# A change to a kernel

A Trainium2 kernel in raw Bass. Each change is traced through the code before it is run; then its result is given, and at the end why.

## The inputs

From the reference program:

~~~python
kernel_name = 'mk_adj_ffn_d4_adj_r2_01db31'
~~~

The reference program's inputs, by name, type and shape:

~~~text
x: float32 [2048, 128]
adj: int32 [2048, 2048]
L0_gnn_W: float32 [128, 128]
L0_gnn_a: float32 [256, 1]
L0_ffn_Wg: float32 [128, 8]
L0_ffn_bg: float32 [8]
L0_ffn_W1: float32 [8, 128, 256]
L0_ffn_b1: float32 [8, 256]
L0_ffn_W2: float32 [8, 256, 128]
L0_ffn_b2: float32 [8, 128]
L1_gnn_W: float32 [128, 128]
L1_gnn_a: float32 [256]
L1_ffn_W_in: float32 [128, 644]
L1_ffn_conv_w: float32 [384, 4]
L1_ffn_conv_b: float32 [384]
L1_ffn_dt_bias: float32 [4]
L1_ffn_A_log: float32 [4]
L1_ffn_D: float32 [4]
L1_ffn_norm_w: float32 [256]
L1_ffn_W_out: float32 [256, 128]
L1_ffn_W_lin: float32 [128, 128]
L1_ffn_b_lin: float32 [128]
L2_gnn_weight: float32 [256, 128]
L2_gnn_bias: float32 [128]
L2_ffn_Wg: float32 [8, 128]
L2_ffn_bg: float32 [8]
L2_ffn_W1: float32 [8, 512, 128]
L2_ffn_b1: float32 [8, 512]
L2_ffn_W2: float32 [8, 128, 512]
L2_ffn_b2: float32 [8, 128]
L3_gnn_W: float32 [128, 128]
L3_gnn_a: float32 [256, 1]
L3_gnn_wtrans: float32 [256, 128]
L3_ffn_W_fx: float32 [512, 128]
L3_ffn_b_fx: float32 [512]
L3_ffn_W_x: float32 [512, 128]
L3_ffn_b_x: float32 [512]
L3_ffn_W_slice: float32 [64, 64]
L3_ffn_b_slice: float32 [64]
L3_ffn_temperature: float32 [1, 8, 1, 1]
L3_ffn_hy_in_w: float32 [1168, 512]
L3_ffn_hy_conv_w: float32 [640, 3]
L3_ffn_hy_conv_b: float32 [640]
L3_ffn_hy_dt_bias: float32 [8]
L3_ffn_hy_A_log: float32 [8]
L3_ffn_hy_D: float32 [8]
L3_ffn_hy_fcD_w: float32 [8, 512]
L3_ffn_hy_norm_w: float32 [512]
L3_ffn_hy_out_w: float32 [512, 512]
L3_ffn_out_w: float32 [128, 512]
L3_ffn_out_b: float32 [128]
~~~

## The kernel

This version passes the check below. Parts that the changes do not touch are left out, as marked.

~~~python
from contextlib import ExitStack
import numpy as np
import concourse.bass as bass
from concourse import mybir
F32 = mybir.dt.float32
BF16 = mybir.dt.bfloat16
F32R = mybir.dt.float32r
I32 = mybir.dt.int32
ALU = mybir.AluOpType
ACT = mybir.ActivationFunctionType
AX = mybir.AxisListType
P = 128
N = 2048
D = 128
NT = N // P
NG = N // 512
# ... lines 17 to 20 left out
E = 8
HC = {"L0": 2, "L2": 4}
# ... lines 23 to 35 left out
STAGES = ["gnn0", "moe0", "gnn1", "mamba", "sage", "moe2", "gnn3", "slice"]
def program(nc, t, outs):
    with ExitStack() as ctx:
# ... lines 39 to 49 left out
        def S(name):
            name = reused.get(name, (name,))[0]
            if name not in sems:
                sems[name] = ctx.enter_context(nc.semaphore(name))
            return sems[name]
        x = sb("x", [P, NT, D])
        hT = sb("hT", [P, N])
        adjT = sb("adjT", [P, NT, N], BF16)
        ps = ctx.enter_context(nc.psum_tensor("ps", [P, 8, 512], F32))
# ... lines 59 to 80 left out
        with ExitStack() as beneath:
# ... lines 82 to 85 left out
            hT_parts = under("hT_parts", [P, 2, N])
# ... lines 87 to 98 left out
        comb8 = big[0:E, 3 * N:4 * N]
# ... lines 100 to 102 left out
        gate_w = sb("gate_w", [P, 2, E])
        gate_b = sb("gate_b", [P, 2, E])
        first = sb("first", [P, E])
        b1_T = {"L0": sb("b1_T0", [P, E * 2]), "L2": sb("b1_T2", [P, E * 4])}
        b2 = sb("b2", [E, 2, D])
        top = sb("top", [P, 8, NT, E])
        topm = sb("topm", [P, 8, NT])
        comb = sb("comb", [P, E, NT])
        comb_T = sb("comb_T", [P, P])
        comb_dram = {L: nc.dram_tensor(f"comb_{L}", [E, N], F32, kind="Internal").ap() for L in ("L0", "L2")}
# ... lines 113 to 140 left out
        after = sb("after", [P, P])
# ... lines 142 to 216 left out
        before = sb("before", [SG, SG])
# ... lines 218 to 231 left out
        def norm_pool(pool, n):
# ... lines 233 to 235 left out
            for c in range(NG):
                tiles = slice(4 * c, 4 * c + 4)
# ... lines 238 to 244 left out
        def norm_vector(dve, n, c):
            tiles = slice(4 * c, 4 * c + 4)
# ... lines 247 to 250 left out
            for i in range(4 * c, 4 * c + 2):
                dve.tensor_scalar(norm_row(n, i), x[:, i, :], mean_var[:, i, 0:1], rstd[:, i:i + 1],
                                  ALU.subtract, ALU.mult).then_inc(S("h_rows"), 1)
# ... lines 254 to 259 left out
        def norm_tensor(pe, n, c, bank):
            for i in range(4 * c, 4 * c + 4):
# ... lines 262 to 265 left out
                pe.transpose(ps[:, bank, (i % 4) * P:(i % 4 + 1) * P], norm_row(n, i), ident[:, :])\
                    .then_inc(S("h_turned"), 1)
        def norm_turned(act, n, c, bank):
            act.wait_ge(S("h_turned"), NT * n + 4 * (c + 1))
            act.copy(hT[:, c * 512:(c + 1) * 512], ps[:, bank, :]).then_inc(S("hT"), 1)
# ... lines 271 to 282 left out
        def whole_norm_tensor(pe, n):
            for c in range(NG):
                if c >= 2:
                    pe.wait_ge(S("hT"), NG * n + c - 1)
                norm_tensor(pe, n, c, 6 + c % 2)
        def hT_ready(eng, n, c=NG - 1):
            eng.wait_ge(S("hT"), NG * n + c + 1)
        GAT = {"L0": 0, "L1": 1, "L3": 2}
        VAL = {"L0": [0], "L1": [1], "L3": [2, 3]}
        SEG0 = {"L0": 0, "L1": NG, "L3": 2 * NG}
        PASSES = {"L0": 1, "L1": 1, "L3": 2}
        def gat_segments(L):
            return [(SEG0[L] + c * PASSES[L] + sign, c, sign) for c in range(NG) for sign in range(PASSES[L])]
        def value_banks(c):
            return 4 + 2 * (c % 2)
        def pair(b0, c0, c1):
            return ps[:, b0:b0 + 2, 0:2 * VC].rearrange("p b (k c) -> p b k c", c=VC)[:, :, :, c0:c1]
        def by_pair(ap):
            return ap.rearrange("p (b k) d -> p b k d", k=2)
        def gat_setup_tensor(pe):
            pe.wait_ge(S("gat_loaded"), 16 * 2)
            for l in range(3):
                mm = pe.matmul(ps[:, 7, 2 * l:2 * l + 2], gat_wT[:, l, :], gat_a[:, l, :], start=True, stop=True)
            mm.then_inc(S("score_vec"), 1)
        def gat_setup_vector(dve):
            dve.memset(zeros[:, :], 0.0).then_inc(S("zeros"), 1)
            dve.wait_ge(S("gat_loaded"), 16 * 2)
            dve.tensor_copy(value_w[:, :, 0:D], gat_values).then_inc(S("value_w"), 1)
            dve.wait_ge(S("score_vec"), 1)
            dve.tensor_copy(value_w[:, 0:3, D:D + 2], ps[:, 7, 0:6].rearrange("p (l k) -> p l k", l=3))\
                .then_inc(S("value_w"), 1)
        def gat_tensor(pe, L, n):
            l, v = GAT[L], VAL[L]
            pe.wait_ge(S("value_w"), 2)
            def values(c):
                hT_ready(pe, n, c)
                if c >= 2:
                    pe.wait_ge(S("values_kept"), NG * l + c - 1)
                b0, w = value_banks(c), D + 2
                for i in range(4):
                    mm = pe.matmul(ps[:, b0 + i // 2, i % 2 * w:(i % 2 + 1) * w],
                                   hT[:, (4 * c + i) * P:(4 * c + i + 1) * P], value_w[:, v[0], :],
                                   start=True, stop=True)
                mm.then_inc(S("values"), 1)
                if L != "L3":
                    return
                if c:
                    pe.wait_ge(S("neg_kept"), c)
                for i in range(4):
                    mm = pe.matmul(ps[:, 2 + i // 2, i % 2 * D:(i % 2 + 1) * D],
                                   hT[:, (4 * c + i) * P:(4 * c + i + 1) * P], value_w[:, v[1], 0:D],
                                   start=True, stop=True)
                mm.then_inc(S("neg_values"), 1)
            for c in range(NG):
                if c >= 2:
                    pe.wait_ge(S("hT"), NG * n + c - 1)
                norm_tensor(pe, n, c, c % 2)
                if c:
                    values(c - 1)
            values(NG - 1)
            pe.wait_ge(S("scores"), NG * (l + 1))
            pe.transpose(ps[0:NT, 0, 0:P], scores[:, 1, :], ident[:, :]).then_inc(S("scores_turned"), 1)
            pe.wait_ge(S("extremes"), l + 1 if L != "L3" else 4)
            for s in range(PASSES[L]):
                mm = pe.matmul(ps[:, 1, s * NT:(s + 1) * NT], extremes[:, s:s + 1].to_broadcast([NT, P]),
                               ident[0:NT, 0:NT], start=True, stop=True)
            mm.then_inc(S("extremes_spread"), 1)
            def spread_rise(k, c, sign):
                pe.wait_ge(S("Rcol"), SEG0[L] // NG + sign + 1)
                if k - SEG0[L] < 2:
                    pe.wait_ge(S("values_kept"), NG * (l + 1))
                else:
                    pe.wait_ge(S("scaled"), NT * (k - 1))
                for i in range(4):
                    mm = pe.matmul(ps[:, 6 + k % 2, i * P:(i + 1) * P],
                                   Rcol[:, sign, 4 * c + i:4 * c + i + 1].to_broadcast([P, P]), ident[:, :],
                                   start=True, stop=True)
                mm.then_inc(S("R"), 1)
            segments = gat_segments(L)
            spread_rise(*segments[0])
            for k, c, sign in segments:
                if k - SEG0[L] < 2:
                    if L == "L3":
                        pe.wait_ge(S("neg_kept"), NG)
                else:
                    pe.wait_ge(S("acc_read"), k - 1)
                b0 = 2 * (k % 2)
# ... lines 370 to 376 stand in the diff
                        mm = pe.matmul(ps[:, b0 + i // 2, i % 2 * VC:(i % 2 + 1) * VC],
# ... lines 378 to 384 stand in the diff
                act.wait_ge(S("values"), NG * l + c + 1)
                b0, w = value_banks(c), D + 2
                act.copy(scores[:, :, 4 * c:4 * c + 4].rearrange("p s (b k) -> p b k s", k=2),
                         ps[:, b0:b0 + 2, 0:2 * w].rearrange("p b (k c) -> p b k c", c=w)[:, :, :, D:D + 2])\
                    .then_inc(S("scores"), 1)
                act.copy(by_pair(G[:, 0, 4 * c:4 * c + 4, 0:D]),
                         ps[:, b0:b0 + 2, 0:2 * w].rearrange("p b (k c) -> p b k c", c=w)[:, :, :, 0:D])\
                    .then_inc(S("values_kept"), 1)
                if L == "L3":
                    act.wait_ge(S("neg_values"), c + 1)
                    act.copy(by_pair(G[:, 1, 4 * c:4 * c + 4, 0:D]),
                             ps[:, 2:4, 0:2 * D].rearrange("p b (k c) -> p b k c", c=D)).then_inc(S("neg_kept"), 1)
            for c in range(NG):
                norm_scalar(act, n, c)
                if c:
                    norm_turned(act, n, c - 1, (c - 1) % 2)
                if c >= 2:
                    keep(c - 2)
            norm_turned(act, n, NG - 1, 1)
            keep(NG - 2)
            keep(NG - 1)
            for s in range(PASSES[L]):
                sign = -1.0 if s else 1.0
                act.wait_ge(S("rise_at"), SEG0[L] // NG + s + 1)
                act.activation(Rcol[:, s, :], rise_at[:, s, :], ACT.Exp, bias=0.0 if s else -SHIFT,
                               scale=sign * RISE).then_inc(S("Rcol"), 1)
                act.wait_ge(S("s2_rel"), SEG0[L] // NG + s + 1)
                act.activation(KF[:, s, :], s2_rel[:, s, :], ACT.Exp, bias=0.0 if s else SHIFT, scale=sign)\
                    .then_inc(S("KF"), 1)
                act.activation(F[:, s, :], s2_rel[:, s, :], ACT.Exp, scale=sign * SLOPE).then_inc(S("F"), 1)
            act.wait_ge(S("KF"), SEG0[L] // NG + PASSES[L])
            def exponential(c):
                if L == "L1":
                    return
                act.wait_ge(S("att"), {"L0": 0, "L3": 2 * NG}[L] + c + 1)
                act.activation(elu[:, c % 2, :, :], att[:, c % 2, :, :], ACT.Exp).then_inc(S("elu"), 1)
            for k, c, sign in gat_segments(L):
                act.wait_ge(S("R"), k + 1)
                for j in range(NT):
                    at = NT * k + j
                    if at >= SLOTS:
                        act.wait_ge(S("weights"), at - SLOTS + 1)
                    act.activation(scaled[:, j % SLOTS, :], ps[:, 6 + k % 2, :], ACT.Identity, bias=0.0,
                                   scale=KF[:, sign, j:j + 1]).then_inc(S("scaled"), 1)
# ... lines 429 to 441 stand in the diff
            if L == "L0":
                gat_setup_vector(dve)
            for c in range(1, NG):
                norm_stats(dve, n, c)
                norm_vector(dve, n, c - 1)
            norm_vector(dve, n, NG - 1)
            dve.memset(G[:, 0:PASSES[L], :, D], 1.0).then_inc(S("G_ones"), 1)
            dve.wait_ge(S("scores"), NG * (l + 1))
            dve.wait_ge(S("scores_turned"), l + 1)
            dve.tensor_reduce(extremes[:, 0:1], ps[0:NT, 0, 0:P], AX.X, ALU.max).then_inc(S("extremes"), 1)
            if L == "L3":
                dve.tensor_reduce(extremes[:, 1:2], ps[0:NT, 0, 0:P], AX.X, ALU.min).then_inc(S("extremes"), 1)
            dve.wait_ge(S("extremes_spread"), l + 1)
            for s in range(PASSES[L]):
                dve.tensor_reduce(bound[:, s:s + 1], ps[:, 1, s * NT:(s + 1) * NT], AX.X, ALU.min if s else ALU.max)\
                    .then_inc(S("bound"), 1)
            for s in range(PASSES[L]):
                dve.wait_ge(S("bound"), SEG0[L] // NG + s + 1)
                dve.tensor_scalar(rise_at[:, s, :], scores[:, 0, :], bound[:, s:s + 1], CLAMP, ALU.add, ALU.min)\
                    .then_inc(S("rise_at") if s == 0 else S("rise_cut"), 1)
                if s:
                    dve.wait_ge(S("rise_cut"), 1)
                    dve.tensor_scalar(rise_at[:, s, :], rise_at[:, s, :], -CLAMP, None, ALU.max)\
                        .then_inc(S("rise_at"), 1)
                dve.tensor_scalar(s2_rel[:, s, :], scores[:, 1, :], bound[:, s:s + 1], None, ALU.subtract)\
                    .then_inc(S("s2_rel"), 1)
            dve.wait_ge(S("F"), SEG0[L] // NG + PASSES[L])
            def weigh(k, c, sign, j):
                at = NT * k + j
                if L == "L0" and j == 0:
                    dve.wait_ge(S(f"adj_landed{c}"), 32)
                dve.wait_ge(S("scaled"), at + 1)
                if at >= SLOTS:
                    dve.wait_ge(S("weights_used"), at - SLOTS + 1)
                dve.scalar_tensor_tensor(PR[:, j % SLOTS, :], scaled[:, j % SLOTS, :], F[:, sign, j:j + 1],
                                         adjT[:, j, c * 512:(c + 1) * 512], ALU.min if sign else ALU.max, ALU.mult)\
                    .then_inc(S("weights"), 1)
            def attend(k, c, sign):
                dve.wait_ge(S("weights_used"), NT * (k + 1))
                b0 = 2 * (k % 2)
                dve.reciprocal(rowrec[:, k % 2, :].rearrange("p (b k) -> p b k", k=2), pair(b0, D, VC).squeeze(3))\
                    .then_inc(S("rowrec"), 1)
                dve.wait_ge(S("rowrec"), k + 1)
                out = att_pos if L == "L3" and sign == 0 else att
                name = "att_pos" if L == "L3" and sign == 0 else "att"
                if L == "L3" and sign == 1:
                    out, name = elu, "att_neg"
                dve.tensor_tensor(by_pair(out[:, c % 2, :, :]), pair(b0, 0, D),
                                  rowrec[:, k % 2, :].rearrange("p (b k) -> p b k", k=2).unsqueeze(3)
                                  .to_broadcast([P, 2, 2, D]), ALU.mult).then_inc(S(name), 1)
                dve.sem_inc(S("acc_read"), 1)
                if L == "L3" and sign == 1:
                    dve.wait_ge(S("att_neg"), c + 1)
                    dve.tensor_tensor(att[:, c % 2, :, :], att_pos[:, c % 2, :, :], elu[:, c % 2, :, :], ALU.subtract)\
                        .then_inc(S("att"), 1)
            def add_rows(c):
                tiles = slice(4 * c, 4 * c + 4)
                at = {"L0": 0, "L1": NG, "L3": 2 * NG}[L] + c + 1
                dve.wait_ge(S("att"), at)
                if L == "L1":
                    dve.tensor_tensor(x[:, tiles, :], x[:, tiles, :], att[:, c % 2, :, :], ALU.add)\
                        .then_inc(S("x_updates"), 1)
                else:
                    dve.scalar_tensor_tensor(x[:, tiles, :], att[:, c % 2, :, :], 0.0, x[:, tiles, :],
                                             ALU.max, ALU.add).then_inc(S("elu_sum"), 1)
            def add_negative(c):
                if L == "L1":
                    return
                tiles = slice(4 * c, 4 * c + 4)
                at = {"L0": 0, "L3": NG}[L] + c + 1
                dve.wait_ge(S("elu"), at)
                dve.wait_ge(S("elu_sum"), at)
                dve.scalar_tensor_tensor(x[:, tiles, :], elu[:, c % 2, :, :], 1.0, x[:, tiles, :],
                                         ALU.min, ALU.add).then_inc(S("x_updates"), 1)
            segments = gat_segments(L)
            for k, c, sign in segments:
                for j in range(NT):
                    weigh(k, c, sign, j)
                    if j == 3 and k > SEG0[L]:
                        attend(*segments[k - 1 - SEG0[L]])
                    if c and sign == 0:
                        if j == 4:
                            add_rows(c - 1)
                        if j == 6:
# ... lines 526 to 538 stand in the diff
        MOE = {"L0": 0, "L2": 1}
        ITEMS = {L: NG * HC[L] for L in HC}
        BASE = {"L0": 0, "L2": E * ITEMS["L0"]}
        def moe_items(L):
            out = []
            for s in range(2):
                for c in range(NG):
# ... lines 546 to 561 stand in the diff
                                   stop=flags["first"] and step == 2, skip_group_check=not flags["first"])
                mm.then_inc(S(done), 1)
            def up(jj, item, extra=0):
                i, s, c, k = item
                at = jj * per + (base + i + extra)
                if (c, k) == (0, 0):
                    pe.wait_ge(S("w_lo"), jj * 4 + (2 * (E * m + s + 1) + (4 if extra else 0)))
                pe.wait_ge(S("act_h"), at + 1)
                thrice(ps[:, 4 + i % RING, :], [w_parts[:, s, 0, q, k * P:(k + 1) * P] for q in range(2)],
                       [hT_parts[:, q, c * 512:(c + 1) * 512] for q in range(2)], "up", first=True)
            def down(jj, item):
                i, s, c, k = item
                pe.wait_ge(S("h_lo"), jj * per + (base + i + 1 + RING))
                thrice(ps[:, c, :], [w_parts[:, s, 1, q, k * P:(k + 1) * P] for q in range(2)],
                       [h_parts[:, q, i % RING, :] for q in range(2)], "down", first=False)
            pe.wait_ge(S("hT_lo"), NG * (m + 1))
            for i in range(LAG):
                up(0, items[i])
            pe.wait_ge(S("comb"), m + 1)
            pe.transpose(ps[:, 3, 0:P], comb[:, :, :].rearrange("p e i -> p (e i)"), ident[:, :])\
                .then_inc(S("mixing"), 1)
            for c in range(NG):
                if c == 3:
                    pe.wait_ge(S("comb_T"), m + 1)
                for i in range(4):
                    weight = comb[:, 0, 4 * c + i:4 * c + i + 1]
                    mm = pe.matmul(ps[:, c, i * P:(i + 1) * P], weight.to_broadcast([P, P]), ident[:, :],
                                   start=True, stop=True)
                mm.then_inc(S("mixing"), 1)
            pe.wait_ge(S("zeros"), 1)
            for c in range(NG):
                pe.wait_ge(S("first_mix"), NG * m + c + 1)
                for h in range(2):
                    mm = pe.matmul(ps[:, c, h * 256:(h + 1) * 256], zeros[:, 0:P], zeros[:, 0:256],
                                   start=True, stop=False, skip_group_check=True)
                mm.then_inc(S("mixing"), 1)
            pe.wait_ge(S("mixing"), MIXING * m + 9)
            with pe.Fori(0, E // 2 - 1) as jj:
                for i in range(per):
                    if i + LAG < per:
                        up(jj, items[i + LAG])
                    else:
                        up(jj, items[i + LAG - per], per)
                    down(jj, items[i])
            for i in range(per):
                if i + LAG < per:
                    up(E // 2 - 1, items[i + LAG])
                down(E // 2 - 1, items[i])
                s, c, k = items[i][1:]
                if (s, k) == (1, HC[L] - 1):
                    pe.wait_ge(S("comb8"), later("comb8", 16 * (m + 1)))
                    pe.matmul(ps[:, c, :], b2[:, m, :], comb8[:, c * 512:(c + 1) * 512], start=False, stop=False,
                              skip_group_check=True).then_inc(S("mixing"), 1)
            for c in range(NG):
                pe.wait_ge(S("out_T"), NG * m + c + 1)
                for i in range(4):
                    mm = pe.transpose(ps[:, 4 + c, i * P:(i + 1) * P], out_T[:, c, i * P:(i + 1) * P], ident[:, :])
                mm.then_inc(S("out_turned"), 1)
# ... lines 620 to 629 stand in the diff
                act.activation(topm[:, 4, :], topm[:, 4, :], ACT.Exp).then_inc(S("top_exp"), 1)
            with act.Fori(0, E // 2) as jj:
                def high(i):
                    at = jj * per + (base + i)
                    act.wait_ge(S("prod"), at + 1)
                    act.wait_ge(S("down"), at + 1)
                    act.copy(h_parts[:, 0, i % RING, :], act_h[:, i % RING, :]).then_inc(S("h_hi"), 1)
                for i, s, c, k in items:
                    at = jj * per + (base + i)
                    act.wait_ge(S("up"), at + 1)
                    act.wait_ge(S("h_lo"), at + 1)
                    act.sem_inc(S("seen"), 1)
                    act.activation(act_h[:, i % RING, :], ps[:, 4 + i % RING, :], ACT.Gelu if L == "L0" else ACT.Relu,
                                   bias=b1_T[L][:, bass.ds(jj * (2 * HC[L]) + (s * HC[L] + k), 1)])\
                        .then_inc(S("act_h"), 1)
                    if i:
                        high(i - 1)
                high(per - 1)
            for c in range(NG):
# ... lines 649 to 655 stand in the diff
            count = [RANK_STEPS * m]
            def step(ins):
                ins.then_inc(S("top"), 1)
                count[0] += 1
                dve.wait_ge(S("top"), count[0])
            def over_e(ap):
                return ap.unsqueeze(2).to_broadcast([P, NT, E])
            def over_i(ap):
# ... lines 664 to 678 stand in the diff
            step(dve.tensor_reduce(k1, key, AX.X, ALU.max))
            step(dve.tensor_tensor(oh1, key, over_e(k1), ALU.is_equal))
            step(dve.scalar_tensor_tensor(sc2, oh1, -3.0e38, sc, ALU.mult, ALU.add))
            step(dve.tensor_reduce(m2, sc2, AX.X, ALU.max))
            step(dve.tensor_tensor(key, sc2, over_e(m2), ALU.is_equal))
            step(dve.tensor_tensor(key, key, over_i(first[:, :]), ALU.mult))
            step(dve.tensor_reduce(k1, key, AX.X, ALU.max))
            by_e = comb[:, :, :].rearrange("p e i -> p i e")
            if L == "L0":
                dve.tensor_tensor(oh2, key, over_e(k1), ALU.is_equal).then_inc(S("oh2"), 1)
                dve.wait_ge(S("oh2"), 1)
                dve.tensor_tensor(by_e, oh1, oh2, ALU.add).then_inc(S("comb"), 1)
            else:
                p1, p2 = topm[:, 5, :], topm[:, 6, :]
                step(dve.tensor_tensor(topm[:, 4, :], m2, m1, ALU.subtract))
                step(dve.tensor_tensor(oh2, key, over_e(k1), ALU.is_equal))
                dve.wait_ge(S("top_exp"), 1)
                step(dve.tensor_scalar(p1, topm[:, 4, :], 1.0, None, ALU.add))
                step(dve.reciprocal(p1, p1))
                step(dve.tensor_tensor(p2, topm[:, 4, :], p1, ALU.mult))
                dve.tensor_tensor(oh1, oh1, over_e(p1), ALU.mult).then_inc(S("oh2"), 1)
                dve.tensor_tensor(oh2, oh2, over_e(p2), ALU.mult).then_inc(S("oh2"), 1)
                dve.wait_ge(S("oh2"), 3)
                dve.tensor_tensor(by_e, oh1, oh2, ALU.add).then_inc(S("comb"), 1)
            dve.wait_ge(S("mixing"), MIXING * m + 1)
            dve.tensor_copy(comb_T[:, :], ps[:, 3, 0:P]).then_inc(S("comb_T"), 1)
            for c in range(NG):
                dve.wait_ge(S("mixing"), MIXING * m + c + 2)
                dve.tensor_copy(comb_b[:, 0, c * 512:(c + 1) * 512], ps[:, c, :]).then_inc(S("first_mix"), 1)
            with dve.Fori(0, E // 2) as jj:
                def low_part(i):
                    dve.wait_ge(S("h_hi"), jj * per + (base + i + 1))
                    dve.tensor_tensor(h_parts[:, 1, i % RING, :], act_h[:, i % RING, :], h_parts[:, 0, i % RING, :],
                                      ALU.subtract).then_inc(S("h_lo"), 1)
                for i, s, c, k in items:
                    at = jj * per + (base + i)
                    if (s, k) == (0, 0):
                        dve.wait_ge(S("first_mix"), NG * m + c + 1)
                    if (c, k) == (0, 0):
                        dve.wait_ge(S(f"comb_b{s}"), jj * 16 + 16 * ((3 + s) * m + 2))
                    dve.wait_ge(S("act_h"), at + 1 + RING)
                    dve.tensor_tensor(act_h[:, i % RING, :], act_h[:, i % RING, :],
                                      comb_b[:, s, c * 512:(c + 1) * 512], ALU.mult).then_inc(S("prod"), 1)
                    if i:
                        low_part(i - 1)
                low_part(per - 1)
            for c in range(NG):
                dve.wait_ge(S("out_turned"), NG * m + c + 1)
                dve.scalar_tensor_tensor(x[:, 4 * c:4 * c + 4, :], ps[:, 4 + c, :].rearrange("p (i d) -> p i d", d=D),
                                         -1.0 if L == "L0" else 0.0, x[:, 4 * c:4 * c + 4, :], ALU.add, ALU.add)\
                    .then_inc(S("x_updates"), 1)
        def moe_pool(pool, L, before_x):
            m, base, H = MOE[L], BASE[L], HC[L] * P
            pool.wait_ge(S("x_updates"), before_x)
            def split(jj, s):
                pool.wait_ge(S(f"expert_w{s}"), jj * 32 + 32 + 32 * 4 * m)
                pool.sem_inc(S("seen"), 1)
                for w, raw in enumerate((w1_e[:, s, 0:H], w2_e[:, s, :, :].rearrange("p k d -> p (k d)")[:, 0:H])):
                    pool.tensor_copy(w_parts[:, s, w, 0, 0:H], raw).then_inc(S("w_hi"), 1)
                    pool.wait_ge(S("w_hi"), jj * 4 + (2 * (E * m + s) + w + 1))
                    pool.tensor_tensor(w_parts[:, s, w, 1, 0:H], raw, w_parts[:, s, w, 0, 0:H], ALU.subtract)\
                        .then_inc(S("w_lo"), 1)
            for s in range(2):
                split(0, s)
            with pool.Fori(1, E // 2) as jj:
                for s in range(2):
                    pool.wait_ge(S("down"), (jj * 2 + s) * ITEMS[L] + (base - ITEMS[L] + RING))
                    split(jj, s)
        def moe_sync(sp, L, n):
            m, base = MOE[L], BASE[L]
            H = HC[L] * P
            w1, w2 = t[f"{L}_ffn_W1"], t[f"{L}_ffn_W2"]
            def weights(e, s):
                sp.dma_start(w1_e[:, s, 0:H], w1[bass.ds(e, 1), :, :].rearrange("e d h -> d (e h)"))\
                    .then_inc(S(f"expert_w{s}"), 16)
                sp.dma_start(w2_e[:, s, 0:HC[L], :],
                             w2[bass.ds(e, 1), :, :].rearrange("e (k p) d -> p (e k) d", p=P))\
                    .then_inc(S(f"expert_w{s}"), 16)
            def mix(e, s):
                sp.dma_start(comb_b[:, s, :],
                             comb_dram[L][bass.ds(e, 1), :].to_broadcast([P, N])).then_inc(S(f"comb_b{s}"), 16)
            for s in range(2):
                if m:
                    sp.wait_ge(S("w_lo"), 2 * E)
# ... lines 763 to 769 left out
            with sp.Fori(1, E // 2) as jj:
                for s in range(2):
# ... lines 772 to 774 left out
                    sp.wait_ge(S("w_lo"), e * 2 + 2 * (E * m - 1))
# ... lines 776 to 790 left out
        def mamba_tensor(pe, n):
            pe.wait_ge(S("mamba_loaded"), 16 * 10)
            hT_ready(pe, n)
# ... lines 794 to 797 left out
            for i in range(NT):
# ... lines 799 to 801 left out
                pe.matmul(ps[:, i % 4, 0:DI + NH], hT[:, i * P:(i + 1) * P], win_zd[:, :], start=True, stop=True)\
                    .then_inc(S("m_zd"), 1)
            def conv_in(g, q):
# ... lines 805 to 809 left out
                pe.matmul(ps[0:w, conv_bank(g, q), :], win_x[:, c0:c0 + w], hT[:, bass.ts(g + 1, 512)],
# ... lines 811 to 888 left out
        def mamba_scalar(act, n):
# ... lines 890 to 900 left out
            def seed(g, q):
                _, c0, w = PARTS[q]
                if g is not FIRST:
                    act.wait_ge(S("m_conv_tap"), g * 12 + 3 * (q + 1))
                    act.copy(conv_raw[:, q, 0:HALO], conv_raw[:, q, 512:512 + HALO]).then_inc(S("m_halo"), 1)
# ... lines 906 to 908 left out
                bank = conv_bank(g, q)
                act.copy(conv_raw[0:w, q, HALO:HALO + 512], ps[0:w, bank, :]).then_inc(S("m_conv_raw"), 1)
                act.activation(conv[0:w, q, :], ps[0:w, bank, :], ACT.Identity, bias=conv_b[0:w, q:q + 1],
# ... lines 912 to 921 left out
            def rows(g):
                for i in range(4):
# ... lines 924 to 927 left out
                    act.copy(xb_rows[:, i, :], ps[:, 4 + i % 2, 0:DI + NS]).then_inc(S("m_rows"), 1)
# ... lines 929 to 937 left out
            def body(g, last):
                def copy_turned(i):
                    on_chunk(act, g, "m_yT_turned", i)
                    on_chunk(act, g, "m_out", i - 2)
                    act.copy(y_T[:, i % 2, :], ps[:, 3, 0:DI]).then_inc(S("m_yT"), 1)
                def tail(i):
# ... lines 944 to 947 left out
                    act.copy(y_rows[:, bass.ds(g * 4 + i, 1), :], ps[:, 3, DI:DI + D]).then_inc(S("m_y_rows"), 1)
# ... lines 949 to 967 left out
        def mamba_pool(pool):
            pool.wait_ge(S("m_dA"), 1)
            def heads(g, ap, c, w):
                return ap[:, bass.ds(g * 16 + c * NH, NH)].unsqueeze(2).to_broadcast([P, NH, w])
            def tri_times(g, i):
                on_chunk(pool, g, "m_segsum", i - 2)
                pool.tensor_tensor(tri_dA[:, i % 2, :].rearrange("p (h l) -> p h l", h=NH),
                                   tri[:, :].unsqueeze(1).to_broadcast([P, NH, P]), heads(g, dts[:, 4, :], i, P),
                                   ALU.mult).then_inc(S("m_tri_dA"), 1)
            def body(g, last):
                for i in range(4):
# ... lines 979 to 985 left out
                    pool.tensor_tensor(x_skip[:, i % 2, :].rearrange("p (h d) -> p h d", h=NH), x3,
                                       small_in[:, 2, :].unsqueeze(2).to_broadcast([P, NH, HD]), ALU.mult)\
# ... lines 988 to 992 left out
                    pool.tensor_tensor(x_decayed[:, i % 2, :].rearrange("p (h d) -> p h d", h=NH),
                                       x_dt[:, i % 2, :].rearrange("p (h d) -> p h d", h=NH),
                                       last_row.unsqueeze(2).to_broadcast([P, NH, HD]), ALU.mult)\
# ... lines 996 to 1001 left out
        def mamba_vector(dve, n):
# ... lines 1003 to 1021 left out
            dve.tensor_tensor(dt3[0], dt3[0], small_in[:, 0, :].unsqueeze(1).to_broadcast([P, NT, NH]), ALU.add)\
# ... lines 1023 to 1031 left out
            dve.scalar_tensor_tensor(dt3[4], dt3[3], -1.0, exp_A[:, :].unsqueeze(1).to_broadcast([P, NT, NH]),
# ... lines 1033 to 1053 left out
            def masked(g):
                dve.wait_ge(S("m_cb"), g + 2)
                dve.tensor_tensor(cb_masked[:, :, :], ps[:, 6, :].rearrange("p (i l) -> p i l", i=4),
                                  tri[:, :].unsqueeze(1).to_broadcast([P, 4, P]), ALU.mult)\
                    .then_inc(S("m_cb_masked"), 1)
                dve.wait_ge(S("m_cb_masked"), g + 2)
            def mix(g, i):
                on_chunk(dve, g, "m_decay", i)
                on_chunk(dve, g, "m_y_parts", i - 2)
                dve.tensor_tensor(mixm[:, i % 2, :].rearrange("p (h l) -> p h l", h=NH),
                                  decay[:, i % 2, :].rearrange("p (h l) -> p h l", h=NH),
                                  cb_masked[:, i % 4, :].unsqueeze(1).to_broadcast([P, NH, P]), ALU.mult)\
# ... lines 1066 to 1074 left out
            def body(g, last):
                def heads(ap, rows, c, w):
                    return ap[0:rows, bass.ds(g * 16 + c * NH, NH)].unsqueeze(2).to_broadcast([rows, NH, w])
# ... lines 1078 to 1127 left out
        def add_to_rows(pool, n, bias, name, loaded, count):
            hT_ready(pool, n)
            pool.wait_ge(S(loaded), 16 * count)
            pool.tensor_tensor(x[:, :, :], x[:, :, :], bias[:, :].unsqueeze(1).to_broadcast([P, NT, D]), ALU.add)\
                .then_inc(S(name), 1)
        PW = 3 * D + 1
        def sage_tensor(pe, n):
            pe.wait_ge(S("sage_loaded"), 16 * 2)
            hT_ready(pe, n)
            for i in range(NT):
                pe.matmul(ps[:, i // 2, (i % 2) * 2 * D:(i % 2 + 1) * 2 * D], hT[:, i * P:(i + 1) * P], sage_w[:, :],
# ... lines 1139 to 1152 left out
        def sage_scalar(act):
            for c in range(NG):
                act.wait_ge(S("g_in"), 4 * c + 4)
                act.copy(four(sage_y[:, 4 * c:4 * c + 4, 0:D]), group_of(c)[:, :, :, 0:D]).then_inc(S("g_y1"), 1)
        def sage_vector(dve, n):
            dve.wait_ge(S("g_in"), 4)
            dve.memset(sage_y[:, :, 3 * D:PW], 1.0).then_inc(S("g_y"), 1)
            for step in range(NG + 2):
                for part in range(3):
                    c = step - part
                    if not 0 <= c < NG:
                        continue
                    a = slice(4 * c, 4 * c + 4)
                    if part == 0:
                        dve.wait_ge(S("g_y1"), c + 1)
                        dve.tensor_tensor(four(sage_r[:, a, :]), group_of(c)[:, :, :, 0:D], four(sage_y[:, a, 0:D]),
                                          ALU.subtract).then_inc(S("g_r"), 1)
# ... lines 1170 to 1172 left out
                    if part == 2:
                        dve.wait_ge(S("g_y"), [2, 3, 5, 7][c])
                        dve.tensor_tensor(sage_y[:, a, 2 * D:3 * D], sage_r[:, a, :], sage_y[:, a, D:2 * D],
                                          ALU.subtract).then_inc(S("g_y"), 1)
# ... lines 1177 to 1211 left out
        def heads8(ap, rows, w):
            return ap.unsqueeze(2).to_broadcast([rows, SH, w])
        def by_head(ap):
            return ap.rearrange("p (h g) -> p h g", h=SH)
        def slice_weights_tensor(pe, before_x):
# ... lines 1217 to 1221 left out
            for h in range(SH):
                mm = pe.matmul(ps[:, 1, h * SG:(h + 1) * SG], bx_T[:, h:h + 1].to_broadcast([NS, P]), ws_T,
# ... lines 1224 to 1320 left out
        def slice_scalar(act, n):
# ... lines 1322 to 1325 left out
            def stage(g, i, first):
# ... lines 1327 to 1330 left out
                act.copy(s_hT[:, i % 4, :], hT[:, bass.ds(g * 512 + i * P, P)]).then_inc(S("s_stagedT"), 1)
                act.copy(s_h[:, i % 4, :], h_all[:, bass.ds(g * 4 + i, 1), :]).then_inc(S("s_staged"), 1)
            hT_ready(act, n)
# ... lines 1334 to 1337 left out
            def body(g, last):
                for i in range(4):
# ... lines 1340 to 1342 left out
                    act.copy(sw_T[:, :, bass.ds(g * 512 + i * P, P)],
# ... lines 1344 to 1356 left out
            act.copy(hc_raw[:, 0:4, 2:66], ps[:, 3, 0:256].rearrange("p (q l) -> p q l", q=4)).then_inc(S("y_raw"), 1)
            act.copy(hc_raw[0:NS, 4:6, 2:66], ps[0:NS, 3, 256:384].rearrange("p (q l) -> p q l", q=2))\
# ... lines 1359 to 1368 left out
            act.copy(hx_rows, ps[0:SG, 6, :]).then_inc(S("y_rows"), 1)
# ... lines 1370 to 1374 left out
            act.copy(slice_w.rearrange("p k d -> p (k d)"), ps[:, 2, :]).then_inc(S("y_slice_w"), 1)
        def slice_pool(pool, n):
# ... lines 1377 to 1388 left out
            pool.tensor_tensor(x[:, :, :], x[:, :, :], ob_b.unsqueeze(1).to_broadcast([P, NT, D]), ALU.add)\
                .then_inc(S("s_x_bias"), 1)
        def slice_vector(dve, n):
# ... lines 1392 to 1399 left out
            dve.tensor_tensor(by_head(logit_c), by_head(ps[:, 1, :]), bs_b.unsqueeze(1).to_broadcast([P, SH, SG]),
# ... lines 1401 to 1411 left out
            def centred(g, i):
# ... lines 1413 to 1421 left out
                dve.tensor_tensor(by_head(s_logit[:, b, :]), by_head(s_logit[:, b, :]),
                                  heads8(s_max[:, b, :], P, SG), ALU.subtract).then_inc(S("s_sub"), 1)
# ... lines 1424 to 1450 left out
            for k in range(4):
                for s in range(2):
                    r = slice(s * 64, s * 64 + 64)
# ... lines 1454 to 1459 left out
            dve.tensor_tensor(two(hy_dt[:, 0, :]), two(ps[0:SG, 1, 0:2 * SH]),
                              hy_small[0:SG, 0, :].unsqueeze(1).to_broadcast([SG, 2, SH]), ALU.add)\
# ... lines 1462 to 1470 left out
            dve.scalar_tensor_tensor(two(hy_dt[:, 5, :]), two(hy_dt[:, 4, :]), -1.0,
                                     hy_small[0:SG, 1, :].unsqueeze(1).to_broadcast([SG, 2, SH]),
# ... lines 1473 to 1476 left out
            for s, m in enumerate((tri[0:SG, 0:SG], low[:, :])):
                dve.tensor_tensor(by_head(hy_tdA[:, s, :]), m.unsqueeze(1).to_broadcast([SG, SH, SG]),
# ... lines 1479 to 1505 left out
            for s in range(2):
                d3 = by_head(hy_dec[:, s, :])
                dve.wait_ge(S("y_dec"), after_mamba("y_dec", s + 1))
                dve.tensor_tensor(d3, d3, hy_cbm[:, s, :].unsqueeze(1).to_broadcast([SG, SH, SG]), ALU.mult)\
# ... lines 1510 to 1541 left out
            for s in range(2):
                r = slice(s * 64, s * 64 + 64)
# ... lines 1544 to 1551 left out
        def slice_sync(sp, before_x):
            sp.wait_ge(S("w_lo"), 4 * E)
# ... lines 1554 to 1565 left out
        NORMS = {"gnn0": 0, "moe0": 1, "gnn1": 2, "mamba": 3, "sage": 4, "moe2": 5, "gnn3": 6, "slice": 7}
        UPDATES = {"gnn0": 4, "moe0": 4, "gnn1": 4, "mamba": NT, "sage": NT, "moe2": 4, "gnn3": 4, "slice": 4}
# ... lines 1568 to 1579 left out
        def _(pool):
# ... lines 1581 to 1584 left out
            for c in range(NG):
                for q in range(2):
                    js, cols = slice(8 * q, 8 * q + 8), slice(c * 512, (c + 1) * 512)
                    pool.dma_start(adjT[:, js, cols], adj_rows[:, js, cols]).then_inc(S(f"adj_landed{c}"), 16)
            for s in STAGES:
# ... lines 1590 to 1598 left out
                if s == "slice":
# ... lines 1600 to 1603 left out
        def _(sp):
# ... lines 1605 to 1610 left out
            sp.dma_start(first[:, :], t["first"].partition_broadcast(P)).then_inc(S("moe_loaded"), 16)
            for m, L in enumerate(("L0", "L2")):
                sp.dma_start(gate_w[:, m, :], t[f"{L}_ffn_Wg"]).then_inc(S("moe_loaded"), 16)
                sp.dma_start(gate_b[:, m, :], t[f"{L}_ffn_bg"].partition_broadcast(P)).then_inc(S("moe_loaded"), 16)
                sp.dma_start(b1_T[L][:, :], t[f"{L}_ffn_b1"]).then_inc(S("moe_loaded"), 16)
                sp.dma_start(b2[:, m, :], t[f"{L}_ffn_b2"]).then_inc(S("moe_loaded"), 16)
            for dst, name in ((tri, "tri"), (after, "after"), (win_x, "L1_win_x"), (win_zd, "L1_win_zd"),
                              (conv_w, "L1_conv_w"), (conv_b, "L1_conv_b"), (wout_T, "L1_wout_T"),
                              (w_lin, "L1_W_lin"), (norm_w, "L1_norm_w")):
                sp.dma_start(dst[tuple([slice(None)] * len(dst.shape))], t[name]).then_inc(S("mamba_loaded"), 16)
# ... lines 1621 to 1624 left out
            for s in STAGES:
                if s == "moe0":
                    moe_sync(sp, "L0", 1)
                if s == "moe2":
                    moe_sync(sp, "L2", 5)
                if s == "slice":
                    slice_sync(sp, need[s])
            sp.wait_ge(S("moe_loaded"), 16 * 9)
            parts = NG if STAGES[-1] == "slice" else 1
            for c in range(parts):
                sp.wait_ge(S("x_updates"), x_total - parts + c + 1)
                tiles = slice(c * NT // parts, (c + 1) * NT // parts)
# ... lines 1637 to 1640 left out
        def _(dve):
            for s in STAGES:
# ... lines 1643 to 1650 left out
                if s == "slice":
# ... lines 1652 to 1655 left out
        def _(act):
            for s in STAGES:
# ... lines 1658 to 1667 left out
                if s == "slice":
                    slice_scalar(act, NORMS[s])
        @block.tensor
        def _(pe):
            gat_setup_tensor(pe)
            for s in STAGES:
                if s == "slice":
# ... lines 1675 to 1678 left out
                    gat_tensor(pe, "L" + s[3], NORMS[s])
                if s[:3] == "moe":
                    moe_tensor(pe, "L" + s[3], NORMS[s])
                if s == "mamba":
                    mamba_tensor(pe, NORMS[s])
                if s == "slice":
# ... lines 1685 to 1687 left out
def kernel(**inputs):
# ... lines 1689 to 1694 left out
    arrays = {
        "x": a["x"], "adjT": c(a["adj"].T),
        "ident": _np.eye(P, dtype=_np.float32), "first": _np.arange(E, 0, -1).astype(_np.float32),
    }
    arrays["gat_pack"] = c(_np.concatenate(
        [a[f"{L}_gnn_W"].T for L in ("L0", "L1", "L3")] + [a[f"{L}_gnn_a"].reshape(2, D).T for L in ("L0", "L1", "L3")]
# ... lines 1701 to 1704 left out
    for L in ("L0", "L2"):
        arrays[f"{L}_ffn_bg"], arrays[f"{L}_ffn_b2"] = a[f"{L}_ffn_bg"], a[f"{L}_ffn_b2"]
        arrays[f"{L}_ffn_b1"] = c(a[f"{L}_ffn_b1"].reshape(E * HC[L], P).T)
# ... lines 1708 to 1753 left out
~~~

## The check

Each version is built for the chip and then run in the instruction-level simulator with its race detector on. The run must end, and the outputs must be finite and agree with the reference within bounds. A version can fail by a data race, a semaphore race, a deadlock, NaN or inf, wrong values, a read of memory that it has not written, or a refusal by the build. The simulator fills memory that was never written with NaN and refuses most reads of bytes that still belong to an earlier tile. The race detector takes semaphore waits and drains, with what follows from them, as order. Queue order serves between TensorE's matmuls and transposes, except in the row-tile case below; on another engine it does not order a compute instruction's write after an earlier compute instruction's read, whatever the distance. It also counts as data races, when nothing orders them, two engines on one PSUM bank and 32-partition quadrant, reads included; two matmuls from different row tiles of one tiling mode into one bank and quadrant; and two Pool instructions in which different Q7 cores both read or both write the same 16 partitions, the cores being counted from each operand's start partition. A wait on an engine's compute instruction covers its earlier compute instructions. Most reads of SBUF or PSUM bytes last written under another tensor's name are refused, padding included.

## Change 1, to the kernel above

~~~diff
--- before.py
+++ after.py
@@ -370,7 +370,11 @@
                 for j in range(NT):
                     if j == 2 and k < segments[-1][0]:
                         spread_rise(*segments[k + 1 - SEG0[L]])
+                    if j == 4 and L == "L0" and c >= 2:
+                        gates(pe, 0, n + 1, c - 2, 4 + c % 2)
                     if j == 14 and sign == 0 and c:
+                        if L == "L0" and c >= 3:
+                            pe.wait_ge(S("gate_sums"), c - 2)
                         norm_tensor(pe, n + 1, c - 1, 4 + (c - 1) % 2)
                     pe.wait_ge(S("weights"), NT * k + j + 1)
                     for i in range(4):
@@ -378,7 +382,12 @@
                                        PR[:, j % SLOTS, i * P:(i + 1) * P], G[:, sign, j, :],
                                        start=(j == 0 and i % 2 == 0), stop=(j == NT - 1), skip_group_check=True)
                     mm.then_inc(S("weights_used"), 1)
+            if L == "L0":
+                gates(pe, 0, n + 1, NG - 2, 4 + NG % 2)
+                pe.wait_ge(S("gate_sums"), NG - 2)
             norm_tensor(pe, n + 1, NG - 1, 4 + (NG - 1) % 2)
+            if L == "L0":
+                gates(pe, 0, n + 1, NG - 1, 4 + (NG - 1) % 2)
         def gat_scalar(act, L, n):
             l = GAT[L]
             def keep(c):
@@ -429,13 +438,19 @@
                     if c and sign == 0:
                         if j == 4:
                             exponential(c - 1)
+                        if j == 1 and L == "L0" and c >= 2:
+                            hT_high(act, n + 1, c - 2)
                         if j == 11:
                             norm_scalar(act, n + 1, c - 1)
                 if c and sign == 0:
                     norm_turned(act, n + 1, c - 1, 4 + (c - 1) % 2)
+            if L == "L0":
+                hT_high(act, n + 1, NG - 2)
             exponential(NG - 1)
             norm_scalar(act, n + 1, NG - 1)
             norm_turned(act, n + 1, NG - 1, 4 + (NG - 1) % 2)
+            if L == "L0":
+                hT_high(act, n + 1, NG - 1)
         def gat_vector(dve, L, n):
             l = GAT[L]
             norm_stats(dve, n, 0)
@@ -526,13 +541,23 @@
                             add_negative(c - 1)
                         if j == 7:
                             norm_stats(dve, n + 1, c - 1)
+                        if j == 9 and L == "L0" and c >= 2:
+                            gate_sums(dve, 0, c - 2, 4 + c % 2)
+                            hT_low(dve, 0, c - 2)
                         if j == 11:
                             norm_vector(dve, n + 1, c - 1)
             attend(*segments[-1])
             add_rows(NG - 1)
+            if L == "L0":
+                gate_sums(dve, 0, NG - 2, 4 + NG % 2)
             add_negative(NG - 1)
             norm_stats(dve, n + 1, NG - 1)
+            if L == "L0":
+                hT_low(dve, 0, NG - 2)
             norm_vector(dve, n + 1, NG - 1)
+            if L == "L0":
+                gate_sums(dve, 0, NG - 1, 4 + (NG - 1) % 2)
+                hT_low(dve, 0, NG - 1)
         def gat_pool(pool, n):
             norm_pool(pool, n)
             norm_pool(pool, n + 1)
@@ -546,16 +571,37 @@
                     for k in range(HC[L]):
                         out.append((len(out), s, c, k))
             return out
+        def gates(pe, m, n, c, bank):
+            pe.wait_ge(S("moe_loaded"), 16 * 9)
+            hT_ready(pe, n, c)
+            if c >= 2:
+                pe.wait_ge(S("gate_sums"), NG * m + c - 1)
+            for i in range(4):
+                mm = pe.matmul(ps[:, bank, i * E:(i + 1) * E], hT[:, (4 * c + i) * P:(4 * c + i + 1) * P],
+                               gate_w[:, m, :], start=True, stop=True)
+            mm.then_inc(S("gates"), 1)
+        def gate_sums(dve, m, c, bank):
+            dve.wait_ge(S("moe_loaded"), 16 * 9)
+            dve.wait_ge(S("gates"), NG * m + c + 1)
+            dve.tensor_tensor(top[:, 0, 4 * c:4 * c + 4, :], ps[:, bank, 0:4 * E].rearrange("p (i e) -> p i e", e=E),
+                              gate_b[:, m, :].unsqueeze(1).to_broadcast([P, 4, E]), ALU.add)\
+                .then_inc(S("gate_sums"), 1)
+        def hT_high(act, n, c):
+            hT_ready(act, n, c)
+            cols = slice(c * 512, (c + 1) * 512)
+            act.copy(hT_parts[:, 0, cols], hT[:, cols]).then_inc(S("hT_hi"), 1)
+        def hT_low(dve, m, c):
+            cols = slice(c * 512, (c + 1) * 512)
+            dve.wait_ge(S("hT_hi"), NG * m + c + 1)
+            dve.tensor_tensor(hT_parts[:, 1, cols], hT[:, cols], hT_parts[:, 0, cols], ALU.subtract)\
+                .then_inc(S("hT_lo"), 1)
         def moe_tensor(pe, L, n):
             m, items, base = MOE[L], moe_items(L), BASE[L]
             per = len(items)
-            pe.wait_ge(S("moe_loaded"), 16 * 9)
-            for i in range(NT):
-                if i % 4 == 0:
-                    hT_ready(pe, n, i // 4)
-                mm = pe.matmul(ps[:, 0, i * E:(i + 1) * E], hT[:, i * P:(i + 1) * P], gate_w[:, m, :],
-                               start=True, stop=True)
-            mm.then_inc(S("gates"), 1)
+            if L == "L2":
+                for c in range(NG):
+                    gates(pe, m, n, c, 6 + c % 2)
+            pe.wait_ge(S("gate_sums"), NG * (m + 1))
             def thrice(out, w, xs, done, **flags):
                 for step, (p, q) in enumerate(((0, 0), (0, 1), (1, 0))):
                     mm = pe.matmul(out, w[p], xs[q], start=flags["first"] and step == 0,
@@ -620,10 +666,9 @@
         def moe_scalar(act, L, n):
             m, items, base = MOE[L], moe_items(L), BASE[L]
             per = len(items)
-            for c in range(NG):
-                hT_ready(act, n, c)
-                cols = slice(c * 512, (c + 1) * 512)
-                act.copy(hT_parts[:, 0, cols], hT[:, cols]).then_inc(S("hT_hi"), 1)
+            if L == "L2":
+                for c in range(NG):
+                    hT_high(act, n, c)
             act.wait_ge(S("moe_loaded"), 16 * 9)
             if L == "L2":
                 act.wait_ge(S("top"), 2 * RANK_STEPS + 1)
@@ -649,7 +694,7 @@
                 act.wait_ge(S("mixing"), MIXING * m + 10 + c)
                 act.copy(out_T[:, c, :], ps[:, c, :]).then_inc(S("out_T"), 1)
         MIXING = 13
-        RANK_STEPS = 11
+        RANK_STEPS = 10
         def moe_vector(dve, L, n):
             m, items, base = MOE[L], moe_items(L), BASE[L]
             per = len(items)
@@ -664,15 +709,11 @@
                 return ap.unsqueeze(1).to_broadcast([P, NT, E])
             sc, key, oh1, oh2, sc2 = (top[:, q, :, :] for q in range(5))
             m1, m2, k1 = (topm[:, q, :] for q in range(3))
-            for c in range(NG):
-                cols = slice(c * 512, (c + 1) * 512)
-                dve.wait_ge(S("hT_hi"), NG * m + c + 1)
-                dve.tensor_tensor(hT_parts[:, 1, cols], hT[:, cols], hT_parts[:, 0, cols], ALU.subtract)\
-                    .then_inc(S("hT_lo"), 1)
-            dve.wait_ge(S("moe_loaded"), 16 * 9)
-            dve.wait_ge(S("gates"), m + 1)
-            step(dve.tensor_tensor(sc, ps[:, 0, 0:NT * E].rearrange("p (i e) -> p i e", e=E),
-                                   over_i(gate_b[:, m, :]), ALU.add))
+            if L == "L2":
+                for c in range(NG):
+                    gate_sums(dve, m, c, 6 + c % 2)
+                    hT_low(dve, m, c)
+            dve.wait_ge(S("gate_sums"), NG * (m + 1))
             step(dve.tensor_reduce(m1, sc, AX.X, ALU.max))
             step(dve.tensor_tensor(key, sc, over_e(m1), ALU.is_equal))
             step(dve.tensor_tensor(key, key, over_i(first[:, :]), ALU.mult))
~~~

### Trace

1. Hunks in order.
 - `gat_tensor`: L0 gains `gates` for chunk c-2 at j == 4 into bank 4+c%2, a `gate_sums` wait before `norm_tensor`, and tail calls.
 - `gat_scalar`: L0 gains `hT_high`, which writes hT_parts half 0 and increments hT_hi.
 - `gat_vector`: L0 gains `gate_sums` (reads banks 4/5, writes top[:, 0]) and `hT_low` (hT_parts half 1, hT_lo).
 - Helpers: four are defined. `gates` now increments once per chunk, and semaphore `gate_sums` is new.
 - `moe_tensor`: bank 0 gates are removed. L2 calls `gates` into banks 6+c%2, then waits for gate_sums.
 - `moe_scalar`: the copies remain for L2 only.
 - RANK_STEPS goes from 11 to 10.
 - `moe_vector`: the sc step is removed, and L2 runs `gate_sums` and `hT_low` per chunk.

2. Does L0 overwrite a bank before its reader is done? NG = 4, n+1 = 1.
 - Segment c=1, j=14 transposes chunk 0 into bank 4, and ACT copies it at segment end (hT 5).
 - Segment c=2, j=4: `gates` chunk 0 goes to bank 4+2%2 = 4 after hT >= 5, so the copy is done. At j=14 chunk 1 is transposed into bank 5.
 - Segment c=3, j=4: `gates` chunk 1 goes to bank 5 after hT >= 6. At j=14, `gate_sums` >= 1 precedes chunk 2 into bank 4, so DVE has read bank 4.
 - Tail: `gates` chunk 2 goes to bank 4 after hT >= 7 and gate_sums >= 1. Then gate_sums >= 2 precedes chunk 3 into bank 5. `gates` chunk 3 uses bank 5 after hT >= 8.
 The accumulators use banks 0 to 3 and R uses 6 and 7. Each hand-over has its wait, so the L0 banks hold.

3. Can these L0 waits deadlock? At c=2, j=4 PE waits for the copy that ACT issues after its segment 1. That copy needs h_turned, incremented by PE at j=14 of segment 1, and ACT's `scaled` work there depends on `R` and on weights of earlier segments plus segment 1, whose matmuls PE has already issued. DVE reaches `gate_sums` chunk 0 at c=2, j=9. `weights_used` lets it get there, because PE leaves j=4 once hT is 5. At c=3, j=14 PE needs gate_sums 1, already passed by DVE in segment 2. At the tail, gate_sums 2 comes from c=3, j=9. `moe_loaded` receives 1 + 2*4 = 9 loads issued before the stages on sp. No cycle is visible.

4. Are hT_parts and top written safely in L0? `hT_high` chunk 0 runs after hT >= 5, and `hT_low` waits hT_hi >= 1, which also covers ACT's earlier hT copy. Half 0 and half 1 are disjoint. `top` is its own `sb` buffer. `hT_parts` is made by `under`, and what shares its bytes is in lines left out, so no finding rests there. `gate_b` and `gate_w` are covered by the moe_loaded waits.

5. Does RANK_STEPS agree? The L0 steps now are m1, key, key*first, k1, oh1, sc2, m2, key, key*first, k1: 10. L2 starts its count at 10, reaches 20, and the `m2 - m1` step makes 21. ACT waits for 2*10+1 = 21. Each removed increment is matched. The first reduce of sc waits `gate_sums` >= NG*(m+1): 4, then 8, as issued. `gates` counts 1..4 and 5..8, and `gate_sums` waits NG*m+c+1. These agree. How `reused` maps names is left out.

6. Operands: the `gates` output is 8 fp32 columns, at 0 to 31 of one bank, start=True and stop=True each. The Trainium skill, on PSUM, says such a first matmul clears the bank's bits, not data, so four complete groups side by side keep their values. `gate_sums` reads one PSUM input and one SBUF input, legal for VectorE.

7. Is L2 as safe as L0 in the banks it picks? `gates(pe, m, n, c, 6 + c % 2)` has n = 5. Norms 0/1, 2/3 and 6/7 come from the gat stages, so norm 5 must be made before moe2 by a norm of its own. `whole_norm_tensor` is the printed routine for a norm outside a gat stage, and its call site is left out. It does `norm_tensor(pe, n, c, 6 + c % 2)`: chunks 0 and 2 in bank 6, chunks 1 and 3 in bank 7. Its waits for `hT` are only `if c >= 2: wait hT >= NG*n + c - 1`:
 - chunk 2 waits hT >= 21, then transposes into bank 6;
 - chunk 3 waits hT >= 22, then transposes into bank 7.
 After the last transpose PE knows only that chunks 0 and 1 have been copied.

8. PE then enters `moe_tensor`. `gates` c=0 waits moe_loaded (long met) and `hT_ready(pe, 5, 0)`, hT >= 21, already met. It writes ps[:, 6, 0:32]. Bank 6 still holds chunk 2's transposes, which ACT reads with `act.copy(hT[...], ps[:, bank, :])` and signals only by hT = 23. Is there some other wait between? For c=0 the `c >= 2` gate_sums guard is skipped. For c=1, hT >= 22 is also already met, and it writes bank 7 while chunk 3's copy signals hT = 24. PE's queue order covers the transposes, not ACT's read.

9. Did the removed code have this exposure? It wrote ps[:, 0, ...], a bank the norm does not use, so per-chunk hT waits sufficed there. In the L0 path of step 2, chunk c's `gates` comes before the next transpose into that bank. In L2 all four transposes have been issued first, so `hT_ready` for chunk 0 proves nothing about chunk 2's read.

10. Consequence: ACT's read of bank 6 (all quadrants) and PE's matmul write to it are unordered. The Trainium skill's PSUM page calls simultaneous access by two engines to one bank and quadrant a collision, and the check counts the pair. Overwritten columns 0 to 31 of chunk 2 could also give wrong hT, but the missing order comes first.

11. Remaining places: `gates` c=2 in L2 waits hT >= 23 and gate_sums >= 5, and c=3 waits hT >= 24 and gate_sums >= 6, so they are sound. `hT_high` and `hT_low` in L2 keep their waits.

12. Weighing: the L0 interleaving and the counts close. The L2 gates for chunks 0 and 1 enter banks 6 and 7 with no wait for ACT's copies of chunks 2 and 3. The left-out call site of the norm could alter this. The forecast is a data race in PSUM at moe2.

Verdict before the run: it fails with a data race (chance of passing: 9 in 100).

### Result

The version failed with a data race.

~~~text
PsumBankConflict: PSUM bank conflict (core 0): PE WRITE(ps) and the earlier Activation READ(ps) both use PSUM bank 6, partitions 0-31, and nothing orders them: the earlier instruction is Activation instruction #526 and engine PE is only synchronized with Activation instructions through #525.
Prior Instruction I-4541 : ACT TensorCopy wait:S[h_turned]>=92 out=[dt.float32@hT_set+1024:[[2048, 128], [1, 512]]] in=[dt.float32@ps_set+3072:[[4096, 128], [1, 512]]]  update:S[hT]++1
Current Instruction I-7389 :  PE Matmult wait:S[hT]>=21 out=[dt.float32@ps_set+3072:[[4096, 128], [1, 8]]] in=[dt.float32@gate_w_set+8:[[16, 128], [1, 8]], dt.float32@hT_set:[[2048, 128], [1, 128]]] start_tensor_calc=True stop_tensor_calc=True tile_size=(128, 128) tile_position=(0, 0) 
~~~

## Trying a fix

Step 8 found this fault. ACT's copy I-4541 waits `h_turned` >= 92 = 16*5 + 12, chunk 2; PE's I-7389 waits only `hT` >= 21, chunk 0. L2 chunks 0 and 1 need `hT` 23 and 24 before entering banks 6 and 7.

~~~diff
--- before.py
+++ after.py
@@ -601,4 +601,5 @@
             if L == "L2":
                 for c in range(NG):
+                    hT_ready(pe, n, min(c + 2, NG - 1))
                     gates(pe, m, n, c, 6 + c % 2)
             pe.wait_ge(S("gate_sums"), NG * (m + 1))
~~~

The new waits are `hT` >= 23 for chunk 0 and 24 for the rest, so ACT's last reads of banks 6 and 7 precede PE's writes. No count changes. ACT needs only transposes that PE issued earlier, so no cycle appears. Later reuse is held by `gate_sums`. The remaining risk is a hidden fault after moe2's start, in `top`, the new counts or bytes shared in left-out lines; the printed counts agree, so that risk weighs little. Chance of passing: 90 in 100.

The patched version passed the check.

The run confirms that `hT_ready(pe, n, min(c + 2, NG - 1))` gives the check the order it lacked, with the L0 interleaving and the counts kept; the patched version was not run on a chip. It cures the fault. It gives up a possible overlap: in L2, gates of chunks 0 and 1 now wait for ACT's copies of chunks 2 and 3. The bank 7 wait was not tested alone.

## Why change 1 failed

The deciding rule is the check's: two engines on one PSUM bank and quadrant need an order, reads included. The removed code was protected by its bank, since it wrote bank 0, which the norm's copies do not read.

A chip could be harmed: the Trainium skill's PSUM page gives a collision error with wrong reads, and the matmul could overwrite columns before they are copied.

The trace in hindsight. The forecast was right. Steps 7 and 8 decided it, and they hold. Step 7 rested on the left-out call site of the norm; the message's h_turned >= 92 (chunk 2, n = 5) and the offset 3072 = 6*512 confirm the norm's index and bank 6. The second pair of step 8, bank 7 for c = 1 against chunk 3's copy, was not reported by a run; the patched version orders it as well, by hT >= 24. The patched version keeps the L0 interleaving and RANK_STEPS = 10, so the check does not object to what steps 2, 3 and 5 accepted. It also raises no objection on the left-out sharing of `hT_parts` in step 4.

To carry over. When per-chunk work is moved into a PSUM bank that an earlier stage rotates through, compare the chunk its wait covers with the chunk last placed in that bank: readiness of chunk 0 says nothing about the read of chunk 2.
